# A change to a kernel

A Trainium2 kernel in raw Bass. Each change is traced through the code before it is run; then its result is given, and at the end why.

## The inputs

The reference program's inputs, by name, type and shape:

~~~text
x: float32 [6250, 128]
src: int32 [100000]
dst: int32 [100000]
edge_attr_16: float32 [100000, 16]
L0_gnn_Wk: float32 [128, 128]
L0_gnn_bk: float32 [128]
L0_gnn_Wq: float32 [128, 128]
L0_gnn_bq: float32 [128]
L0_gnn_Wv: float32 [128, 128]
L0_gnn_bv: float32 [128]
L0_gnn_Wa: float32 [128, 128]
L0_gnn_ba: float32 [128]
L0_gnn_rel_att: float32 [8, 16, 16]
L0_gnn_rel_msg: float32 [8, 16, 16]
L0_gnn_rel_pri: float32 [8]
L0_gnn_skip: float32 [1]
L1_gnn_We: float32 [16, 128]
L1_gnn_be: float32 [128]
L1_gnn_W1: float32 [4, 128, 128]
L1_gnn_b1: float32 [4, 128]
L1_gnn_W2: float32 [4, 128, 128]
L1_gnn_b2: float32 [4, 128]
L1_gnn_gamma: float32 [4, 128]
L1_gnn_beta: float32 [4, 128]
L2_gnn_W1: float32 [128, 128]
L2_gnn_b1: float32 [128]
L2_gnn_W2: float32 [128, 128]
L2_gnn_b2: float32 [128]
L3_gnn_W: float32 [128, 128]
L3_gnn_W_self: float32 [128, 128]
~~~

## The kernel

This version passes the check below. Parts that the changes do not touch are left out, as marked.

~~~python
# ... lines 1 to 4 stand in the diff
from concourse import mybir
def build_program(nc, t, out):
    f32, i32 = mybir.dt.float32, mybir.dt.int32
    ALU, ACT, AX = mybir.AluOpType, mybir.ActivationFunctionType, mybir.AxisListType
    ds = bass.ds
    P = 128
    N, D = t["x"].shape
    E, ED = t["edge_attr_16"].shape
    LAYERS = t["L1_gnn_W1"].shape[0]
    HEADS, DK = t["L0_gnn_rel_att"].shape[:2]
    J = 4
    CHUNK = J * P
    CHUNKS = -(-E // CHUNK)
    EP = CHUNKS * CHUNK
    WINDOWS = -(-N // P)
# ... lines 20 to 22 left out
    STEPS = CHUNKS + WINDOWS - 1
    LAST = STEPS
    assert STEPS % 2 == 0 and CHUNKS % 4 == 0 and WINDOWS % 2 == 1
    RING = 7
    GROUP = 7
# ... lines 28 to 30 left out
    AGGW = D + HEADS + 1
# ... lines 32 to 34 left out
    CHUNK_, SLOT_, WIN_, GROUP_, END_ = (0, 255), (8, 7), (11, 63), (17, 7), (20, 1)
    UNROLL = 4
    BEFORE = 1
    ROWS = 2 * UNROLL
    assert LAST % UNROLL == 0 and GROUP >= UNROLL
    assert CHUNKS <= 255 and RING <= 7 and WINDOWS < 63 and WINDOWS // GROUP < 8
    assert LAST + ROWS <= 2 * P
    HALVES = ((0, 4), (4, 7))
# ... lines 43 to 49 stand in the diff
            return ctx.enter_context(nc.sbuf_tensor(name, shape, dt))
        def pb(name, shape, dt=f32):
            return ctx.enter_context(nc.psum_tensor(name, shape, dt))
        def sem(name):
            return ctx.enter_context(nc.semaphore(name))
        def dram(name, shape, dt=f32):
            return nc.dram_tensor(name, shape, dt).ap()
        src_d = dram("src_padded", (2, EP), i32)
        attr_d = dram("edge_attr_padded", (EP, ED))
        dst_d = dram("dst_padded", (EP,))
        steps_d = dram("step_table_rows", (2 * P,), i32)
        kv_d = dram("kv_rows", (NP, 2 * D))
        tab_d = dram("node_rows", (2, NP, D))
        v_d = dram("value_rows_by_edge", (CHUNKS, P, J * D))
        score_d = dram("scores_by_edge", (EP * HEADS,))
# ... lines 65 to 70 stand in the diff
        sums = sb("sums", [P, max(WINDOWS * AGGW, kv_words)])
        agg = sums[:, 0:WINDOWS * AGGW].rearrange("p (w k) -> p w k", k=AGGW)
        kv_rows = sums[:, 0:kv_words].rearrange("p (s j d) -> p s j d", s=RING, j=J)
        score = sb("score", [P, CHUNKS, FH])
        q_res = sb("q_res", [P, WINDOWS + 1, D])
# ... lines 76 to 78 left out
        ring = rows[:, 0:RING * CHUNK].rearrange("p (s j d) -> p s j d", s=RING, j=J)
        dst_rows = rows[:, 0:RING * CHUNK].rearrange("p (s e) -> p s e", s=RING)
        vals = rows[:, :].rearrange("p (s j k) -> p s j k", s=RING, j=J)
# ... lines 82 to 87 stand in the diff
        gate = sb("gate", [P, 2, J, D])
        group_y = gate[:, :, :, :].rearrange("p u j d -> p (u j) d")[:, 0:GROUP]
        GROUP_WORDS = GROUP * D
        nodes = sb("nodes", [P, 3 * GROUP_WORDS])
# ... lines 92 to 96 left out
        self_t = score_words[:, GROUP_WORDS:2 * GROUP_WORDS]
        node_u = nodes[:, 0:2 * D].rearrange("p (u d) -> p u d", d=D)
        node_t = nodes[:, GROUP_WORDS:GROUP_WORDS + 2 * D].rearrange("p (u d) -> p u d", d=D)
# ... lines 100 to 105 stand in the diff
        group_nmr = sb("group_nmr", [P, GROUP])
# ... lines 107 to 130 left out
        ident = sb("ident", [P, P])
# ... lines 132 to 141 left out
        cf = sb("cf", [P, 3, 2])
        wf = sb("wf", [P, 3, 2])
        div = sb("div", [P, WINDOWS])
        div_i = sb("div_i", [P, WINDOWS], i32)
# ... lines 146 to 151 stand in the diff
        mv = sb("mv", [P, WINDOWS, 2])
# ... lines 153 to 180 left out
        ends = sb("ends", [P, 4, HEADS])
# ... lines 182 to 185 left out
        ps_seg = [pb("ps_seg0", [P, 512]), pb("ps_seg1", [P, 512])]
        ps_big = [pb("ps_big0", [P, 512]), pb("ps_big1", [P, 512])]
        seg_banks = lambda k: ps_seg + ps_big if isinstance(k, int) and k == 1 else ps_seg
        ps_t = [pb("ps_t0", [P, 512]), pb("ps_t1", [P, 512])]
        ps_mm = [pb("ps_mm0", [P, 512]), pb("ps_mm1", [P, 512])]
        numbers = ps_mm[0][:, 0:P]
# ... lines 192 to 199 left out
        lasts_spread = sem("lasts_spread")
# ... lines 201 to 206 stand in the diff
        w_turned = sem("w_turned")
# ... lines 208 to 217 left out
        h0_ready = sem("h0_ready")
# ... lines 219 to 221 left out
        qkv_kept = sem("qkv_kept")
        h0_kept = sem("h0_kept")
# ... lines 224 to 247 left out
        rows_ready = sem("rows_ready")
        onehot_ready = sem("onehot_ready")
# ... lines 250 to 255 left out
        segsum_ready = sem("segsum_ready")
        agg_added = sem("agg_added")
# ... lines 258 to 260 left out
        agg_cleared = sem("agg_cleared")
        agg_zeroed = sem("agg_zeroed")
        gates_added = sem("gates_added")
        msg_ready = sem("msg_ready")
# ... lines 265 to 270 left out
        node_turned = sem("node_turned")
# ... lines 272 to 274 left out
        node_mm2_ready = sem("node_mm2_ready")
# ... lines 276 to 297 left out
        LIN_PASS = CONV_PASS + 2
# ... lines 299 to 304 stand in the diff
        def wait_alone(eng, name, semaphore, value):
            eng.wait_ge(semaphore, value).then_inc(waits_alone[name], 1)
        def one_before(value, count):
            return nc.s_assert_within(value - 1, 0, count - 2, skip_runtime_bounds_check_because="it is inside an If of value != 0")
        class Chain:
            def __init__(self, eng, semaphore, base=0):
                self.eng, self.sem, self.base, self.n = eng, semaphore, base, 0
            def __call__(self, ins, alone=False):
                ins.then_inc(self.sem, 1)
                self.n += 1
                if alone:
                    wait_alone(self.eng, "dve", self.sem, self.base + self.n)
                else:
                    self.eng.wait_ge(self.sem, self.base + self.n)
        load_no = itertools.count()
        class StepRow:
            def __init__(self, rows, at):
                self.rows, self.at = rows, at
            def get(self, field, most, step=0):
                shift, mask = field
                value = (self.rows[self.at + step] >> shift) & mask
                return nc.s_assert_within(value, 0, most, skip_runtime_bounds_check_because="the table holds no more")
            def ends(self, step):
                return (self.rows[self.at + step] >> END_[0]) != 0
        def each_step(eng, name, body, after=None, buffers=2, behind=None, turns=(0, LAST // UNROLL)):
            def load_rows(first):
                regs = [eng.alloc_register(f"{name}_row{i}_{next(load_no)}") for i in range(ROWS)]
                eng.load(regs, steps[0:1, ds(first, ROWS)])
                return [eng.snap(r, donate=True) for r in regs], regs
            def make_turn(i):
                rows_, regs = load_rows(i * UNROLL)
                for n in range(UNROLL):
                    body(i * UNROLL + (n + 1), (n + 1) % buffers, i * (UNROLL // 2) + (n + 1) // 2, StepRow(rows_, n + 1 + BEFORE))
                    if behind is not None and n + 1 in behind:
                        turn_ = StepRow(rows_, UNROLL + BEFORE)
                        with eng.If(turn_.ends(-1 - UNROLL)):
                            behind[n + 1](turn_.get(GROUP_, GROUPS - 1, -1 - UNROLL))
                if after is not None:
                    after(i * UNROLL + UNROLL, StepRow(rows_, UNROLL + BEFORE))
                for r in regs:
                    eng.free_register(r)
            begin, end = turns
            if begin == 0:
                rows_, regs = load_rows(0)
                body(0, 0, 0, StepRow(rows_, BEFORE))
                for r in regs:
                    eng.free_register(r)
            if end - begin == 1:
                make_turn(begin)
            else:
                with engine_loop(eng, begin, end) as i:
# ... lines 356 to 361 stand in the diff
            with engine_loop(eng, 1, WINDOWS // 2) as i:
                body(i * 2, 0, i)
                body(i * 2 + 1, 1, i)
# ... lines 365 to 381 left out
        def is_first(s):
            return isinstance(s, int) and s == 0
# ... lines 384 to 418 left out
        def _(sp):
# ... lines 420 to 460 left out
            sp.dma_start(dst_ch[:, :].rearrange("p (c j) -> p c j", j=J),
                         dst_d.rearrange("(c p j) -> p c j", p=P, j=J)).then_inc(dst_ch_loaded, 16)
            sp.wait_ge(table_made, 1)
# ... lines 464 to 469 stand in the diff
                wait_alone(sp, "sp", qkv_kept, w + 1)
# ... lines 471 to 485 left out
            def load_free(first, count):
                regs = [sp.alloc_register(f"free_at{i}_{next(load_no)}") for i in range(count)]
                sp.load(regs, free_at[0:1, ds(first, count)])
                return [sp.snap(r, donate=True) & 255 for r in regs], regs
            def chunk_pass(k, kind, read_sem, read_base, table=0, also=None):
# ... lines 491 to 522 left out
                wait_alone(sp, "sp", read_sem, read_base)
# ... lines 524 to 535 left out
                def make_turn(turn, half, more=True):
                    early = 0 if isinstance(turn, int) and turn == 1 else 1
                    freed, regs = load_free(turn * RING - (RING + early), RING + early)
                    for r in range(RING):
                        if kind == "scores":
                            wait_alone(sp, "sp", read_sem, freed[early + r])
                            sp.wait_ge(spilled[r], turn * 16).then_inc(slot_free, 1)
                        elif gathers:
                            sp.wait_ge(read_sem, freed[early + r] + read_base).then_inc(slot_free, 1)
                        else:
                            wait_alone(sp, "sp", read_sem, freed[early + r] + read_base)
                        fill(turn * RING + r, r)
                        if kind == "scores":
                            follow(turn, r)
                            if r == 1 and early:
                                wait_alone(sp, "sp", score_added, freed[0])
                                store_scores(turn - 2)
                    if gathers and more:
                        load_idx(turn + 1, 1 - half)
                    for reg in regs:
                        sp.free_register(reg)
# ... lines 557 to 570 left out
            sp.wait_ge(score_added, N_STEP)
# ... lines 572 to 576 left out
            sp.wait_ge(exp_ready, HEADS)
# ... lines 578 to 584 stand in the diff
                one = lambda a: a[ds(l, 1)]
# ... lines 586 to 593 left out
            sp.wait_ge(gates_added, LAYERS * N_STEP)
# ... lines 595 to 599 left out
        def _(pool):
# ... lines 601 to 641 left out
            def gather_pass(k, table, gated=False):
                first = isinstance(k, int) and k == 0
# ... lines 644 to 651 left out
                def body(c, n, pair):
                    half, r = divmod(n, RING)
                    turn = pair * 2 + half
                    if r == 0:
                        pool.wait_ge(idx_loaded[half], (pairs_before + pair + 1) * 16)
                    wait_alone(pool, "pool", slot_free, before * RING + c + 1)
                    for j in range(J):
                        pool.indirect_dma_start(
                            target[:, r, j, :], None, table,
                            bass.IndirectOffsetOnAxis(ap=idx[:, half, r, j:j + 1], axis=0)).then_inc(rows_landed[r], 16)
                        if first:
                            if j == 0 and not (isinstance(c, int) and c < 2):
                                tell_rows((r - 2) % RING, turn if r >= 2 else turn - 1)
                        elif j == J - 2 and not is_first(c):
                            tell_rows((r - 1) % RING, turn if r >= 1 else turn - 1)
# ... lines 667 to 669 left out
            def keep_h(w, u, turn):
                pool.wait_ge(h0_ready, w + 1)
# ... lines 672 to 677 stand in the diff
                wait_alone(pool, "pool", values_landed[r], (turn + 1) * 16)
                nc.gpsimd.tensor_copy(vals[:, r, :, D:D + HEADS],
                                      score[:, ds(c, 1), :].rearrange("p c (j h) -> p (c j) h", h=HEADS))
                nc.gpsimd.tensor_tensor(
# ... lines 682 to 685 left out
                    op=ALU.mult).then_inc(weighted, 1)
# ... lines 687 to 696 left out
        def _(pe):
# ... lines 698 to 772 left out
            def sum_segments(k, s, u, row, width, rhs, ready, ready_at):
                if not (isinstance(k, int) and k == 1):
                    pe.wait_ge(onehot_ready, onehot_no(k, s))
                for sem_, at in zip(ready, ready_at):
                    pe.wait_ge(sem_, at)
                banks = seg_banks(k)
                if len(banks) > 2 and not (isinstance(s, int) and s < len(banks)):
                    pe.wait_ge(agg_added, s - 3)
                for j in range(J):
                    last = nc.tensor.matmul(banks[u % len(banks)][:, 0:width], onehots[:, u, j, :], rhs(j), start=j == 0, stop=j == J - 1)
                last.then_inc(segsum_ready, 1)
# ... lines 784 to 808 left out
            def attend(s, u, turn, row):
                slot = row.get(SLOT_, RING - 1)
                if u % 2 == 0:
                    pe.wait_ge(even_ready, turn + 1)
                else:
                    pe.wait_ge(onehot_ready, N_ONEHOT + turn + 1)
                sum_segments(1, s, u, row, COLS, lambda j: vals[:, ds(slot, 1), j, :].rearrange("p s k -> p (s k)"),
                             (weighted,), (row.get(CHUNK_, CHUNKS - 1) + 1,))
            pe.wait_ge(ones_set, 1)
            for turns in ((0, 1), (1, LAST // UNROLL)):
# ... lines 819 to 824 stand in the diff
                def layer_turn(g):
                    turn_group(n, g, halves_u)
                def layer_hidden(g):
# ... lines 828 to 831 left out
                                         start=True, stop=True).then_inc(node_mm1_ready, 1)
# ... lines 833 to 854 stand in the diff
                k = CONV_PASS + i_conv
                n_conv = sum_no(k)
                def conv_turn(g):
                    turn_group(n_conv, g, halves_u if i_conv < 2 else halves_u + halves_self)
                def conv_sum(g):
                    if i_conv < 2:
                        sum_products(n_conv, g, halves_u, lambda i: [(of_window(group_t, i), w_conv[:, i_conv, :])],
                                     lambda h: wait_alone(pe, "pe", node_t_ready, g * 2 + (n_conv * GROUPS * 2 + h + 2)))
                    else:
# ... lines 864 to 874 stand in the diff
        def _(act):
            act.sem_inc(node_t_ready, 1)
# ... lines 877 to 963 left out
            def copy_group(n, g, copies):
                for m, (to, bank, (a, b)) in enumerate(copies):
                    act.wait_ge(node_turned, (n * GROUPS + g) * 2 + (g * (len(copies) - 2) + (m + 2)))
                    nc.scalar.copy(to[:, a * P:b * P], bank[:, 0:(b - a) * P]).then_inc(node_t_ready, 1)
# ... lines 968 to 983 left out
            def finish_and_store(g):
# ... lines 985 to 991 left out
                act.sem_inc(deviation_used, 1)
# ... lines 993 to 996 left out
            act.sem_inc(deviation_used, 1)
            mark_even(1, 0, 0, 0)
            nc.scalar.copy(agg[:, :, :], zero_col[:, :].rearrange("p (a b) -> p a b", a=1)
                           .to_broadcast([P, WINDOWS, AGGW])).then_inc(agg_zeroed, 1)
            each_step(act, "act", mark, buffers=4, behind={2: lambda g: copy_group(0, g, copies_u), 3: attend_group})
            finish_and_store(GROUPS - 2)
# ... lines 1003 to 1008 stand in the diff
# ... lines 1009 to 1011 left out
                def layer_store(g):
# ... lines 1013 to 1024 stand in the diff
# ... lines 1025 to 1038 left out
        def _(dve):
# ... lines 1040 to 1121 left out
            def divide(x, by, quotient, remainder):
# ... lines 1123 to 1129 left out
                chain(V.scalar_tensor_tensor(remainder, whole, -float(by), x, ALU.mult, ALU.add))
            slot_f, group_f, end_f = (table_f[:, n, :] for n in range(3))
            divide(cf[:, 0, :], RING, None, slot_f)
# ... lines 1133 to 1138 stand in the diff
            chain(V.scalar_tensor_tensor(tabi[:, :], end_f, float(1 << SLOT_[0]), cf[:, 0, :], ALU.mult, ALU.add))
            dve.sem_inc(table_made, 1)
# ... lines 1141 to 1152 left out
            V.tensor_copy(b_qkv[:, 1:3, :].rearrange("p a d -> p (a d)"), ps_big[1][:, 0:2 * D]).then_inc(w_ready, 1)
# ... lines 1154 to 1240 left out
            V.tensor_copy(ends[:, 2, :], b_e[:, 0, :]).then_inc(ends_ready, 1)
# ... lines 1242 to 1252 left out
            for h in range(HEADS):
                chain(V.scalar_tensor_tensor(b_e[:, :, h], from_left, carry[:, 0, h:h + 1], b_e[:, :, h], ALU.add, ALU.max))
                chain(V.scalar_tensor_tensor(b_e[:, :, h], from_right, carry[:, 1, h:h + 1], b_e[:, :, h], ALU.add, ALU.max))
# ... lines 1256 to 1261 stand in the diff
                                       numbers.rearrange("p (a n) -> p a n", a=1).to_broadcast([P, J, P]),
# ... lines 1263 to 1296 stand in the diff
            def summed(h, banks=ps_t):
                first, end = HALVES[h]
                return banks[h][:, 0:(end - first) * D].rearrange("p (w d) -> p w d", d=D)
            def win(a, w, width=D):
                return a[:, ds(w, 1), 0:width].rearrange("p w d -> p (w d)")
# ... lines 1302 to 1322 left out
            OPS_NORM = OPS_STATISTICS + 1
# ... lines 1324 to 1329 stand in the diff
                                grp(agg, g).rearrange("p w (h d) -> p w h d", d=DK),
                                rden[:, :, :].rearrange("p w (h a) -> p w h a", a=1).to_broadcast([P, GROUP, HEADS, DK]),
                                ALU.mult).then_inc(node_in_ready, 1)
            def add_attention(g):
                wait_alone(dve, "dve", node_mm2_ready, g * 2 + 2)
# ... lines 1335 to 1339 left out
                dve.sem_inc(node_finished, 1)
# ... lines 1341 to 1354 left out
            dve.wait_ge(segsum_ready, sum_no(1) * N_STEP)
            def mark_ahead(s, u, row, n):
                mark_edges(1, s + n, (u + n) % 4, row.get(CHUNK_, CHUNKS - 1, n), row.get(WIN_, WINDOWS, n))
            def attend(s, u, turn, row):
                if is_first(s):
                    mark_ahead(s, u, row, 1)
                if u % 2 == 1:
# ... lines 1362 to 1368 stand in the diff
                with dve.If(row.ends(-1)):
                    g = row.get(GROUP_, GROUPS - 1, -1)
                    wait_alone(dve, "dve", node_turned, g * 2 + 1)
                    wait_alone(dve, "dve", agg_added, s)
                    start_attention(g)
            wait_alone(dve, "dve", agg_zeroed, 1)
# ... lines 1375 to 1380 stand in the diff
                k = l + L1_PASS
                def start_layer(g):
                    do = Chain(dve, group_chain[1], (l * GROUPS + g) * OPS_LAYER)
                    V.tensor_tensor(group_u, grp(h_res, g), grp(agg, g), ALU.add).then_inc(node_in_ready, 1)
# ... lines 1385 to 1387 left out
                def finish_layer(g):
# ... lines 1389 to 1392 left out
                    dve.sem_inc(node_finished, 1)
# ... lines 1394 to 1403 left out
                    with dve.If(l == LAYERS - 1):
# ... lines 1405 to 1407 left out
                        own(V.scalar_tensor_tensor(grp(h_res, g), group_y[:, :, :], 0.0, across(dinv[:, ds(g * GROUP, GROUP)]),
# ... lines 1409 to 1423 stand in the diff
                def start_conv(g):
                    if i < 2:
                        V.tensor_tensor(group_u, grp(h_res, g), grp(agg, g), ALU.add).then_inc(node_in_ready, 1)
# ... lines 1427 to 1429 left out
                def finish_conv(g):
                    do = Chain(dve, group_chain[2 + i], g * OPS_CONV[i])
                    if i == 2:
                        V.tensor_tensor(of_half(x_res, g, 0), of_half(x_res, g, 0), summed(0), ALU.add)
                        V.tensor_tensor(of_half(x_res, g, 1), of_half(x_res, g, 1), summed(1), ALU.add).then_inc(node_finished, 1)
                        wait_alone(dve, "dve", node_finished, sum_no(k) * GROUPS + g + 2)
                        dve.sem_inc(group_done, 1)
                    else:
# ... lines 1438 to 1442 left out
                        dve.sem_inc(node_finished, 1)
                        do(V.tensor_tensor(grp(h_res, g), grp(h_res, g), down(b_conv[:, i, :]), ALU.add), alone=True)
                        if i == 0:
                            V.scalar_tensor_tensor(grp(h_res, g), grp(h_res, g), 0.0, across(dinv[:, ds(g * GROUP, GROUP)]),
                                                   ALU.max, ALU.mult).then_inc(group_done, 1)
                        else:
                            do(V.scalar_tensor_tensor(grp(x_res, g), grp(h_res, g), 0.0, grp(x_res, g), ALU.max, ALU.add),
                               alone=True)
# ... lines 1451 to 1465 stand in the diff
        'L2_gnn_b1', 'L2_gnn_W2', 'L2_gnn_b2', 'L3_gnn_W', 'L3_gnn_W_self']
# ... lines 1467 to 1480 left out
~~~

## The check

Each version is built for the chip and then run in the instruction-level simulator with its race detector on. The run must end, and the outputs must be finite and agree with the reference within bounds. A version can fail by a data race, a semaphore race, a deadlock, NaN or inf, wrong values, a read of memory that it has not written, or a refusal by the build. The simulator fills memory that was never written with NaN and refuses most reads of bytes that still belong to an earlier tile. The race detector takes semaphore waits and drains, with what follows from them, as order. Queue order serves between TensorE's matmuls and transposes, except in the row-tile case below; on another engine it does not order a compute instruction's write after an earlier compute instruction's read, whatever the distance. It also counts as data races, when nothing orders them, two engines on one PSUM bank and 32-partition quadrant, reads included; two matmuls from different row tiles of one tiling mode into one bank and quadrant; and two Pool instructions in which different Q7 cores both read or both write the same 16 partitions, the cores being counted from each operand's start partition. A wait on an engine's compute instruction covers its earlier compute instructions. Most reads of SBUF or PSUM bytes last written under another tensor's name are refused, padding included.

## Change 1, to the kernel above

~~~diff
--- before.py
+++ after.py
@@ -1,4 +1,4 @@
-from contextlib import ExitStack
+from contextlib import ExitStack, contextmanager
 import itertools
 import numpy as np
 import concourse.bass as bass
@@ -43,7 +43,7 @@
     assert HALVES[-1][1] == GROUP
     N_ONEHOT = LAST + 2
     N_STEP = LAST + 1
-    N_AGG = LAST
+    N_AGG = LAST + 1
     ctx = ExitStack()
     with ctx:
         def sb(name, shape, dt=f32):
@@ -65,6 +65,8 @@
         weight_d = dram("weights_by_edge", (EP * HEADS,))
         attr_sorted_d = dram("edge_attr_sorted", (EP, ED))
         gate_d = dram("gates_by_edge", (CHUNKS, P, J * D))
+        words_d = dram("step_words_by_field", (5, 2 * P), i32)
+        away_d = dram("distances_by_step", (2 * P, CHUNK))
         x_res = sb("x_res", [P, WINDOWS, D])
         h_res = sb("h_res", [P, WINDOWS, D])
         kv_words = RING * J * 2 * D
@@ -82,6 +84,18 @@
         gates = q_res[:, :, :].rearrange("p w d -> p (w d)")[:, 0:RING * J * D]\
             .rearrange("p (s j d) -> p s j d", s=RING, j=J)
         assert D == P
+        SUM_, SLOTS_, COUNT_, ENDS_, ENDED_ = range(5)
+        TURNS_ = LAST // UNROLL
+        SUM_WORDS, ROW_WORDS = 8, 12
+        q_flat = q_res[:, :, :].rearrange("p w d -> p (w d)")
+        away_at = RING * J * D
+        sum_words_at = away_at + (LAST + 2) * J
+        row_words_at = sum_words_at + TURNS_ * SUM_WORDS
+        assert row_words_at + TURNS_ * ROW_WORDS <= (WINDOWS + 1) * D
+        away = q_flat[:, away_at:sum_words_at]
+        sum_words = q_flat[0:1, sum_words_at:row_words_at].bitcast(i32).rearrange("a (i n) -> a i n", n=SUM_WORDS)
+        row_words = q_flat[0:1, row_words_at:row_words_at + TURNS_ * ROW_WORDS].bitcast(i32)\
+            .rearrange("a (i n) -> a i n", n=ROW_WORDS)
         onehots = sb("onehots", [P, 4, J, P])
         onehot, msg = onehots[:, 0:2], onehots[:, 2:4]
         onehot_t = onehot
@@ -100,6 +114,8 @@
         w_qkv = nodes[:, 2 * D:5 * D].rearrange("p (a d) -> p a d", d=D)
         b_qkv = nodes[:, GROUP_WORDS + 2 * D:GROUP_WORDS + 5 * D].rearrange("p (a d) -> p a d", d=D)
         dst_flat = nodes[:, 2 * GROUP_WORDS:2 * GROUP_WORDS + FLAT]
+        away_rows = nodes[:, 0:2 * CHUNK].rearrange("p (g e) -> p g e", g=2)
+        assert 2 * CHUNK <= 2 * GROUP_WORDS
         prod = msg[:, 0, :, 0:D]
         part = sb("part", [P, 2, FH])
         apart = sb("apart", [P, 2, J])
@@ -146,6 +162,9 @@
         table_f = sb("table_f", [P, 3, 2])
         pos_f = sb("pos_f", [P, 3, 2])
         tabi = sb("tabi", [P, 2], i32)
+        word = sb("word", [P, 5, 2], i32)
+        chunk_of = sb("chunk_of", [P, 2], i32)
+        base_of = sb("base_of", [P, 2])
         steps = sb("steps", [1, 2 * P], i32)
         ones_row = sb("ones_row", [P, P])
         stats = sb("stats", [P, WINDOWS, 6])
@@ -201,6 +220,13 @@
         table_made = sem("table_made")
         table_stored = sem("table_stored")
         steps_loaded = sem("steps_loaded")
+        words_made = sem("words_made")
+        words_stored = sem("words_stored")
+        words_loaded = sem("words_loaded")
+        away_fetched = sem("away_fetched")
+        away_made = sem("away_made")
+        away_stored = sem("away_stored")
+        away_loaded = sem("away_loaded")
         cleared = sem("cleared")
         params_loaded = sem("params_loaded")
         x_loaded = sem("x_loaded")
@@ -299,6 +325,7 @@
         GATE_TURNS = CHUNKS // UNROLL
         assert CHUNKS % UNROLL == 0 and UNROLL % 2 == 0 and GATE_TURNS < LAST // UNROLL
         sum_no = lambda k: k - 1
+        WORD_LOADS = 11
         N_ODD = LAST // 2 + 1
         onehot_no = lambda k, s: k * N_ONEHOT + s + (1 if isinstance(k, int) and k == 0 else N_ODD - N_ONEHOT + 1)
         GROUPS = WINDOWS // GROUP
@@ -356,6 +383,29 @@
                     make_turn(i)
         def engine_loop(eng, first, end):
             return eng.Fori(first, end)
+        def each_turn(eng, name, table, columns, body, turns=(0, LAST // UNROLL)):
+            def make_turn(i):
+                regs = [eng.alloc_register(f"{name}_word{n}_{next(load_no)}") for n in range(columns.stop - columns.start)]
+                eng.load(regs, table[0:1, ds(i, 1), columns].rearrange("a i n -> a (i n)"))
+                body(i, [eng.snap(r, donate=True) for r in regs])
+                for r in regs:
+                    eng.free_register(r)
+            begin, end = turns
+            if end - begin == 1:
+                make_turn(begin)
+            else:
+                with engine_loop(eng, begin, end) as i:
+                    make_turn(i)
+        @contextmanager
+        def clamped(eng, words, least, most):
+            regs = [eng.alloc_register(f"clamped{n}_{next(load_no)}") for n in range(len(words))]
+            for r, value in zip(regs, words):
+                eng.reg_alu(r, value, least, ALU.max)
+            yield [up_to(eng.snap(r, donate=True), most) for r in regs]
+            for r in regs:
+                eng.free_register(r)
+        def up_to(value, most):
+            return nc.s_assert_within(value, 0, most, skip_runtime_bounds_check_because="the table holds no more")
         def each_window(eng, body):
             body(0, 0, 0)
             body(1, 1, 0)
@@ -464,6 +514,8 @@
             sp.dma_start(steps_d.rearrange("(g p) -> p g", p=P), tabi[:, :]).then_inc(table_stored, 16)
             sp.wait_ge(table_stored, 16)
             sp.dma_start(steps[0:1, :], steps_d.rearrange("(a s) -> a s", a=1)).then_inc(steps_loaded, 16)
+            sp.wait_ge(words_made, 1)
+            sp.dma_start(words_d.rearrange("f (g p) -> p f g", p=P), word[:, :, :]).then_inc(words_stored, 16)
             sp.dma_start(tab_d[1].rearrange("(p w) d -> p (w d)", p=P),
                          score[:, :, :].rearrange("p c k -> p (c k)")[:, 0:WINDOWS * D]).then_inc(table_cleared, 16)
             def store_kv(w, u, turn):
@@ -578,7 +630,31 @@
             sp.dma_start(flat(weight_d), scan_a).then_inc(weights_stored, 16)
             sp.wait_ge(weights_stored, 16)
             sp.dma_start(score[:, 0:RING, :], by_chunk(weight_d)[:, 0:RING, :]).then_inc(first_weights_loaded, 16)
+            def load_words():
+                sp.wait_ge(away_made, 2)
+                sp.dma_start(away_d.rearrange("(g p) e -> p g e", p=P), away_rows[:, :, :]).then_inc(away_stored, 16)
+                sp.wait_ge(words_stored, 16)
+                by_turn = lambda field, first, count: words_d[field:field + 1, first:first + LAST]\
+                    .rearrange("a (i n) -> a i n", n=UNROLL)[:, :, 0:count]
+                for to, source in (
+                    (sum_words[0:1, :, 0:4], by_turn(SUM_, BEFORE, 4)),
+                    (sum_words[0:1, :, 4:5], by_turn(ENDS_, 0, 1)),
+                    (sum_words[0:1, :, 5:6], by_turn(ENDED_, 0, 1)),
+                    (sum_words[0:1, :, 6:7], by_turn(ENDS_, UNROLL, 1)),
+                    (sum_words[0:1, :, 7:8], by_turn(ENDED_, UNROLL, 1)),
+                    (row_words[0:1, :, 0:4], by_turn(SLOTS_, BEFORE + 1, 4)),
+                    (row_words[0:1, :, 4:5], by_turn(SLOTS_, BEFORE + 1 + UNROLL, 1)),
+                    (row_words[0:1, :, 5:9], by_turn(COUNT_, BEFORE + 1, 4)),
+                    (row_words[0:1, :, 9:10], by_turn(COUNT_, BEFORE + 1 + UNROLL, 1)),
+                    (row_words[0:1, :, 10:11], by_turn(ENDS_, 0, 1)),
+                    (row_words[0:1, :, 11:12], by_turn(ENDED_, 0, 1)),
+                ):
+                    sp.dma_start(to, source).then_inc(words_loaded, 16)
+                sp.wait_ge(away_stored, 16)
+                sp.dma_start(away.rearrange("p (s j) -> p s j", j=J),
+                             away_d[BEFORE:BEFORE + LAST + 2, :].rearrange("s (p j) -> p s j", j=J)).then_inc(away_loaded, 16)
             def load_weights():
+                load_words()
                 sp.dma_start(score[:, RING:CHUNKS, :], by_chunk(weight_d)[:, RING:CHUNKS, :]).then_inc(weights_loaded, 16)
             chunk_pass(1, "values", segsum_ready, 0, also=load_weights)
             def layer_loads(l):
@@ -672,6 +748,11 @@
                 nc.gpsimd.tensor_copy(h_res[:, ds(w, 1), :], node_u[:, u:u + 1, :]).then_inc(h0_kept, 1)
             each_window(pool, keep_h)
             gather_pass(0, kv_d)
+            pool.wait_ge(words_made, 1)
+            pool.wait_ge(qkv_kept, WINDOWS)
+            for g in range(2):
+                pool.indirect_dma_start(away_rows[:, g, :], None, dst_d.rearrange("(c e) -> c e", e=CHUNK),
+                                        bass.IndirectOffsetOnAxis(ap=chunk_of[:, g:g + 1], axis=0)).then_inc(away_fetched, 16)
             pool.wait_ge(first_weights_loaded, 16)
             nc.gpsimd.memset(vals[:, :, :, D + HEADS:COLS], 1.0).then_inc(ones_set, 1)
             def weigh(c, r, turn):
@@ -819,6 +900,9 @@
                 each_step(pe, "pe", attend, buffers=4, behind={1: attend_turn, 2: attend_sum}, turns=turns)
             attend_turn(GROUPS - 1)
             attend_sum(GROUPS - 1)
+            pe.wait_ge(words_loaded, 16 * WORD_LOADS)
+            def chunk_words(tile_, slot, first, count):
+                return tile_.rearrange("p s j d -> p (s j d)")[:, ds(slot + first, count)]
             with pe.Fori(0, LAYERS) as l:
                 k = l + L1_PASS
                 n = l + 1
@@ -833,22 +917,53 @@
                 def layer_sum(g):
                     sum_products(n, g, halves_u, lambda i: [(of_window(group_h, i), w2[:, :])],
                                  lambda h: wait_alone(pe, "pe", node_h_ready, (l * GROUPS + g) * 2 + (h + 1)))
-                def add_gates(s, c, slot, u):
-                    pe.wait_ge(rows_ready, c + sum_no(k) * CHUNKS + 1)
-                    if is_first(s):
-                        wait_alone(pe, "pe", msg_ready, l * N_STEP)
+                add_base = pe.snap(l * N_STEP)
+                def add_gates(slot, u, marked):
+                    for source in (gates, ring):
+                        pe.lower_ap(chunk_words(source, slot, 0, CHUNK))
                     for n, source in enumerate((gates, ring)):
-                        last = nc.tensor.matmul(ps_big[u][:, :], ident[:, :],
-                                                source[:, ds(slot, 1), :, :].rearrange("p s j d -> p (s j d)"),
+                        if n == 1:
+                            pe.wait_ge(onehot_ready, marked)
+                        last = nc.tensor.matmul(ps_big[u][:, :], ident[:, :], chunk_words(source, slot, 0, CHUNK),
                                                 start=n == 0, stop=n == 1)
                     last.then_inc(gates_added, 1)
-                add_gates(0, 0, 0, 0)
-                def edge_layer(s, u, turn, row):
-                    if not (isinstance(s, int) and s == LAST):
-                        add_gates(s + 1, row.get(CHUNK_, CHUNKS - 1, 1), row.get(SLOT_, RING - 1, 1), 1 - u)
-                    sum_segments(k, s, u, row, D, lambda j: msg[:, u, j, 0:D], (msg_ready,), (l * N_STEP + s + 1,))
-                for turns in ((0, LAST // UNROLL - 1), (LAST // UNROLL - 1, LAST // UNROLL)):
-                    each_step(pe, "pe", edge_layer, behind={1: layer_turn, 2: layer_hidden, 3: layer_sum}, turns=turns)
+                def sum_messages(u, told):
+                    pe.wait_ge(msg_ready, told)
+                    for j in range(J):
+                        last = nc.tensor.matmul(ps_seg[u][:, 0:D], onehots[:, u, j, :], msg[:, u, j, 0:D],
+                                                start=j == 0, stop=j == J - 1)
+                    last.then_inc(segsum_ready, 1)
+                row_base = pe.snap(sum_no(k) * CHUNKS)
+                mark_base = pe.snap(onehot_no(k, 0))
+                pe.wait_ge(rows_ready, row_base + 1)
+                wait_alone(pe, "pe", msg_ready, add_base)
+                add_gates(0, 0, mark_base)
+                def first_step(i, words):
+                    with clamped(pe, words[5:6], 1, CHUNKS) as counts:
+                        pe.wait_ge(rows_ready, row_base + counts[0])
+                        add_gates(up_to(words[0], (RING - 1) * CHUNK), 1, mark_base)
+                    sum_messages(0, add_base + 1)
+                each_turn(pe, "pe", row_words, slice(0, 8), first_step, (0, 1))
+                def layer_steps(i, words, more):
+                    told = [pe.compute_val(i * UNROLL + add_base + (n + 1)) for n in range(1, UNROLL + 1)]
+                    marked = [pe.compute_val(i * UNROLL + mark_base + n) for n in range(1, UNROLL + 1)]
+                    steps_to = UNROLL if more else UNROLL - 1
+                    with clamped(pe, words[6:6 + steps_to], 1, CHUNKS) as counts:
+                        landed = [pe.compute_val(row_base + c) for c in counts]
+                    for n in range(1, UNROLL + 1):
+                        u = n % 2
+                        if more or n < UNROLL:
+                            pe.wait_ge(rows_ready, landed[n - 1])
+                            add_gates(up_to(words[n], (RING - 1) * CHUNK), 1 - u, marked[n - 1])
+                        else:
+                            wait_alone(pe, "pe", onehot_ready, marked[n - 1])
+                        sum_messages(u, told[n - 1])
+                        part = {1: layer_turn, 2: layer_hidden, 3: layer_sum}.get(n)
+                        if part is not None:
+                            with pe.If(words[10] != 0), clamped(pe, words[11:12], 0, GROUPS - 1) as group:
+                                part(group[0])
+                for begin, end, more in ((0, TURNS_ - 1, True), (TURNS_ - 1, TURNS_, False)):
+                    each_turn(pe, "pe", row_words, slice(0, 12), lambda i, words: layer_steps(i, words, more), (begin, end))
                 for part in (layer_turn, layer_hidden, layer_sum):
                     part(GROUPS - 1)
             for i_conv in range(3):
@@ -864,11 +979,29 @@
                         sum_products(n_conv, g, halves_u, lambda i: [(of_window(group_t, i), w_conv[:, 2, :]),
                                                                     (of_window(self_t, i), w_conv[:, 3, :])],
                                      lambda h: wait_alone(pe, "pe", node_t_ready, g * 4 + (n_conv * GROUPS * 2 + h + 4)))
-                def convolve(s, u, turn, row):
-                    slot = row.get(SLOT_, RING - 1)
-                    sum_segments(k, s, u, row, D, lambda j: ring[:, ds(slot, 1), j, :].rearrange("p s d -> p (s d)"),
-                                 (), ())
-                each_step(pe, "pe", convolve, behind={1: conv_turn, 2: conv_sum})
+                def sum_rows(slot, u, marked):
+                    pe.wait_ge(onehot_ready, marked)
+                    for j in range(J):
+                        last = nc.tensor.matmul(ps_seg[u][:, 0:D], onehots[:, u, j, :], chunk_words(ring, slot, j * D, D),
+                                                start=j == 0, stop=j == J - 1)
+                    last.then_inc(segsum_ready, 1)
+                pe.wait_ge(rows_ready, n_conv * CHUNKS + 1)
+                sum_rows(0, 0, onehot_no(k, 0))
+                def conv_steps(i, words):
+                    marked = [pe.compute_val(i * UNROLL + onehot_no(k, n)) for n in range(1, UNROLL + 1)]
+                    with clamped(pe, words[5:5 + UNROLL], 1, CHUNKS) as counts:
+                        landed = [pe.compute_val(c + n_conv * CHUNKS) for c in counts]
+                    for n in range(1, UNROLL + 1):
+                        slot = up_to(words[n - 1], (RING - 1) * CHUNK)
+                        pe.wait_ge(rows_ready, landed[n - 1])
+                        for j in range(J):
+                            pe.lower_ap(chunk_words(ring, slot, j * D, D))
+                        sum_rows(slot, n % 2, marked[n - 1])
+                        part = {1: conv_turn, 2: conv_sum}.get(n)
+                        if part is not None:
+                            with pe.If(words[10] != 0), clamped(pe, words[11:12], 0, GROUPS - 1) as group:
+                                part(group[0])
+                each_turn(pe, "pe", row_words, slice(0, 12), conv_steps)
                 conv_turn(GROUPS - 1)
                 conv_sum(GROUPS - 1)
         @block.scalar
@@ -1003,6 +1136,7 @@
             copy_group(0, GROUPS - 1, copies_u)
             finish_and_store(GROUPS - 1)
             nc.scalar.activation(silu_of_zero[:, 1:2], zero_col[:, :], ACT.Silu)
+            act.wait_ge(words_loaded, 16 * WORD_LOADS)
             with act.Fori(0, LAYERS) as l:
                 def hidden(g):
                     for h, (a, b) in enumerate(HALVES):
@@ -1013,12 +1147,23 @@
                     hidden(g)
                     with act.If(g != 0):
                         store_group(l + 1, one_before(g, GROUPS), (l + 1) & 1)
-                def relu(s, u, turn, row):
-                    wait_alone(act, "act", segsum_ready, s + (l + 1) * N_STEP - (0 if is_first(s) else 1))
-                    act.wait_ge(gates_added, l * N_STEP + s + 1)
+                add_base = act.snap(l * N_STEP)
+                def relu(u, added):
+                    act.wait_ge(gates_added, added)
                     nc.scalar.activation(msg[:, u, :, 0:D], ps_big[u][:, :].rearrange("p (j d) -> p j d", d=D), ACT.Relu)\
                         .then_inc(msg_ready, 1)
-                each_step(act, "act", relu, behind={2: lambda g: copy_group(l + 1, g, copies_u), 3: layer_store})
+                def relu_steps(i, words):
+                    added = [act.compute_val(i * UNROLL + add_base + (n + 1)) for n in range(1, UNROLL + 1)]
+                    for n in range(1, UNROLL + 1):
+                        relu(n % 2, added[n - 1])
+                        if n == 2:
+                            with act.If(words[0] != 0), clamped(act, words[1:2], 0, GROUPS - 1) as group:
+                                copy_group(l + 1, group[0], copies_u)
+                        if n == 3:
+                            with act.If(words[0] != 0), clamped(act, words[1:2], 0, GROUPS - 1) as group:
+                                layer_store(group[0])
+                relu(0, add_base + 1)
+                each_turn(act, "act", row_words, slice(10, 12), relu_steps)
                 copy_group(l + 1, GROUPS - 1, copies_u)
                 hidden(GROUPS - 1)
                 store_group(l + 1, GROUPS - 2, (l + 1) & 1)
@@ -1133,6 +1278,14 @@
             for v, group in ((1, end_f), (2, group_f)):
                 divide(wf[:, v, :], GROUP, group, pos_f[:, v, :])
             chain(V.tensor_tensor(end_f, end_f, group_f, ALU.subtract))
+            V.tensor_scalar(word[:, SUM_, :], wf[:, 0, :], float(AGGW), None, ALU.mult)
+            V.tensor_scalar(word[:, SLOTS_, :], slot_f, float(CHUNK), None, ALU.mult)
+            V.tensor_scalar(word[:, COUNT_, :], cf[:, 0, :], 1.0, None, ALU.add)
+            V.tensor_copy(word[:, ENDS_, :], end_f)
+            V.tensor_copy(chunk_of[:, :], cf[:, 0, :])
+            V.tensor_scalar(base_of[:, :], wf[:, 0, :], float(P), None, ALU.mult)
+            V.tensor_copy(word[:, ENDED_, :], group_f).then_inc(words_made, 1)
+            dve.wait_ge(words_made, 1)
             chain(V.scalar_tensor_tensor(end_f, end_f, float(1 << END_[0] - GROUP_[0]), group_f, ALU.mult, ALU.add))
             chain(V.scalar_tensor_tensor(end_f, end_f, float(1 << GROUP_[0] - WIN_[0]), wf[:, 0, :], ALU.mult, ALU.add))
             chain(V.scalar_tensor_tensor(end_f, end_f, float(1 << WIN_[0] - SLOT_[0]), slot_f, ALU.mult, ALU.add))
@@ -1256,6 +1409,10 @@
                 V.tensor_tensor(a_e[:, :, h], score_e[:, :, h], b_e[:, :, h], ALU.subtract).then_inc(shifted, 1)
             dve.wait_ge(shifted, HEADS)
             add_skip(EARLY, GROUPS)
+            dve.wait_ge(away_fetched, 32)
+            for g in range(2):
+                V.tensor_scalar(away_rows[:, g, :], away_rows[:, g, :], base_of[:, g:g + 1], None, ALU.subtract)\
+                    .then_inc(away_made, 1)
             chain(V.tensor_copy(numbers, iota_f[:, :]))
             def mark_edges(k, s, u, c, w):
                 V.scalar_tensor_tensor(onehots[:, u, :, :],
@@ -1263,34 +1420,42 @@
                                        win_base[:, ds(w, 1)],
                                        dst_of(c).rearrange("p (j a) -> p j a", a=1).to_broadcast([P, J, P]),
                                        ALU.add, ALU.is_equal).then_inc(onehot_ready, 1)
-            def begin_pass(k):
-                dve.wait_ge(segsum_ready, sum_no(k) * N_STEP)
-                wait_alone(dve, "dve", agg_cleared, sum_no(k) * GROUPS)
-                if isinstance(k, int):
-                    dve.wait_ge(rows_ready, sum_no(k) * CHUNKS + 1)
-                mark_edges(k, 0, 0, 0, 0)
-            def mark_next(k, s, u, row):
-                if isinstance(k, int):
-                    dve.wait_ge(rows_ready, row.get(CHUNK_, CHUNKS - 1, 1) + (sum_no(k) * CHUNKS + 1))
-                mark_edges(k, s + 1, 1 - u, row.get(CHUNK_, CHUNKS - 1, 1), row.get(WIN_, WINDOWS, 1))
-            def add_previous(k, s, u, row, width):
-                dve.wait_ge(agg_added, s - 1 + sum_no(k) * N_AGG)
-                mine = win(agg, row.get(WIN_, WINDOWS - 1, -1), width)
-                V.tensor_tensor(mine, mine, seg_banks(k)[(u - 1) % len(seg_banks(k))][:, 0:width], ALU.add).then_inc(agg_added, 1)
-            def update_groups(k, start, finish, halves=2):
-                n = sum_no(k)
+            def mark_step(at, u):
+                V.scalar_tensor_tensor(onehots[:, u, :, :],
+                                       numbers.rearrange("p (a n) -> p a n", a=1).to_broadcast([P, J, P]), 0.0,
+                                       away[:, ds(at, J)].rearrange("p (j a) -> p j a", a=1).to_broadcast([P, J, P]),
+                                       ALU.add, ALU.is_equal).then_inc(onehot_ready, 1)
+            def sum_pass(k, start, finish, halves=2):
+                n_ = sum_no(k)
+                base = dve.snap(n_ * N_STEP)
+                wait_alone(dve, "dve", agg_cleared, n_ * GROUPS)
+                dve.wait_ge(segsum_ready, base)
+                mark_step(0, 0)
+                mark_step(J, 1)
                 def end_group(g):
-                    wait_alone(dve, "dve", node_mm2_ready, (n * GROUPS + g) * 2 + 2)
+                    wait_alone(dve, "dve", node_mm2_ready, (n_ * GROUPS + g) * 2 + 2)
                     finish(g)
-                def after(s, row):
-                    with dve.If(row.ends(-1 - UNROLL)):
-                        end_group(row.get(GROUP_, GROUPS - 1, -1 - UNROLL))
-                    with dve.If(row.ends(-1)):
-                        g = row.get(GROUP_, GROUPS - 1, -1)
-                        wait_alone(dve, "dve", node_turned, (n * GROUPS + g) * 2 + (g * (halves - 2) + 1))
-                        wait_alone(dve, "dve", agg_added, s + n * N_AGG)
+                def steps_of(i, words):
+                    upto = [dve.compute_val(i * UNROLL + base + n) for n in range(UNROLL + 1)]
+                    for n in range(1, UNROLL + 1):
+                        mine = sums[:, ds(up_to(words[n - 1], (WINDOWS - 1) * AGGW), D)]
+                        at = i * (UNROLL * J) + (n + 1) * J
+                        dve.wait_ge(agg_added, upto[n - 1])
+                        dve.lower_ap(mine)
+                        dve.lower_ap(away[:, ds(at, J)])
+                        dve.wait_ge(segsum_ready, upto[n])
+                        V.tensor_tensor(mine, mine, ps_seg[(n - 1) % 2][:, 0:D], ALU.add).then_inc(agg_added, 1)
+                        mark_step(at, (n + 1) % 2)
+                    with dve.If(words[4] != 0), clamped(dve, words[5:6], 0, GROUPS - 1) as group:
+                        end_group(group[0])
+                    with dve.If(words[6] != 0), clamped(dve, words[7:8], 0, GROUPS - 1) as group:
+                        g = group[0]
+                        wait_alone(dve, "dve", node_turned, (n_ * GROUPS + g) * 2 + (g * (halves - 2) + 1))
+                        wait_alone(dve, "dve", agg_added, upto[UNROLL])
                         start(g)
-                return after, lambda: end_group(GROUPS - 1)
+                each_turn(dve, "dve", sum_words, slice(0, 8), steps_of)
+                end_group(GROUPS - 1)
+                dve.sem_inc(agg_added, 1)
             def of_half(a, g, h):
                 first, end = HALVES[h]
                 return a[:, ds(g * GROUP + first, end - first), :]
@@ -1324,6 +1489,7 @@
             OPS_ATT = 1 + OPS_STATISTICS
             def start_attention(g):
                 do = Chain(dve, att_chain, g * 2)
+                wait_alone(dve, "dve", away_stored, 16)
                 do(V.tensor_scalar(rden[:, :, :], agg[:, ds(g * GROUP, GROUP), D:D + HEADS], 1e-30, None, ALU.max), alone=True)
                 do(V.reciprocal(rden[:, :, :], rden[:, :, :]), alone=True)
                 V.tensor_tensor(group_u.rearrange("p w (h d) -> p w h d", d=DK),
@@ -1362,7 +1528,9 @@
                     mark_ahead(s, u, row, 2)
                 if not is_first(s):
                     dve.wait_ge(segsum_ready, s)
-                    add_previous(1, s, u, row, AGGW)
+                    dve.wait_ge(agg_added, s - 1)
+                    mine = win(agg, row.get(WIN_, WINDOWS - 1, -1), AGGW)
+                    V.tensor_tensor(mine, mine, seg_banks(1)[(u - 1) % len(seg_banks(1))][:, 0:AGGW], ALU.add).then_inc(agg_added, 1)
             def after_attend(s, row):
                 with dve.If(row.ends(-1 - UNROLL)):
                     finish_attention(row.get(GROUP_, GROUPS - 1, -1 - UNROLL))
@@ -1375,6 +1543,9 @@
             each_step(dve, "dve", attend, after_attend, buffers=4, behind={3: add_attention})
             add_attention(GROUPS - 1)
             finish_attention(GROUPS - 1)
+            dve.sem_inc(agg_added, 1)
+            dve.wait_ge(words_loaded, 16 * WORD_LOADS)
+            dve.wait_ge(away_loaded, 16)
             inverse_root(chain, dinv[:, :], agg[:, :, D + HEADS], 1.0, root_all[:, 0, :], root_all[:, 1, :])
             OPS_LAYER, OPS_RESIDUAL = OPS_STATISTICS + 4, 1 + OPS_NORM + 1
             with dve.Fori(0, LAYERS) as l:
@@ -1409,15 +1580,7 @@
                                                    ALU.max, ALU.mult), alone=True)
                         assert own.n == OPS_RESIDUAL
                     dve.sem_inc(group_done, 1)
-                begin_pass(k)
-                def edge_layer(s, u, turn, row):
-                    dve.wait_ge(segsum_ready, sum_no(k) * N_STEP + s)
-                    if not is_first(s):
-                        add_previous(k, s, u, row, D)
-                    mark_next(k, s, u, row)
-                after, end_last = update_groups(k, start_layer, finish_layer)
-                each_step(dve, "dve", edge_layer, after)
-                end_last()
+                sum_pass(k, start_layer, finish_layer)
             OPS_CONV = (2, 3 + OPS_NORM, 0)
             for i in range(3):
                 k = CONV_PASS + i
@@ -1451,15 +1614,7 @@
                             normalise(do, x_res, g)
                             V.tensor_scalar(grp(h_res, g), group_y[:, :, :], 0.0, None, ALU.max).then_inc(group_done, 1)
                     assert do.n == OPS_CONV[i]
-                begin_pass(k)
-                def convolve(s, u, turn, row):
-                    dve.wait_ge(segsum_ready, sum_no(k) * N_STEP + s)
-                    if not is_first(s):
-                        add_previous(k, s, u, row, D)
-                    mark_next(k, s, u, row)
-                after, end_last = update_groups(k, start_conv, finish_conv, 2 if i < 2 else 4)
-                each_step(dve, "dve", convolve, after)
-                end_last()
+                sum_pass(k, start_conv, finish_conv, 2 if i < 2 else 4)
 _INS = ['x', 'src', 'dst', 'edge_attr_16', 'L0_gnn_Wk', 'L0_gnn_bk', 'L0_gnn_Wq', 'L0_gnn_bq', 'L0_gnn_Wv', 'L0_gnn_bv',
         'L0_gnn_Wa', 'L0_gnn_ba', 'L0_gnn_rel_att', 'L0_gnn_rel_msg', 'L0_gnn_rel_pri', 'L0_gnn_skip', 'L1_gnn_We',
         'L1_gnn_be', 'L1_gnn_W1', 'L1_gnn_b1', 'L1_gnn_W2', 'L1_gnn_b2', 'L1_gnn_gamma', 'L1_gnn_beta', 'L2_gnn_W1',
~~~

### Trace

1. The diff, hunk by hunk:
- Import: adds `contextmanager`.
- `N_AGG` becomes `LAST + 1`.
- DRAM: `words_d`, `away_d`.
- `q_res` tail: views `away`, `sum_words`, `row_words`.
- `nodes`: view `away_rows`, words 0 to 1023.
- Small tiles `word`, `chunk_of`, `base_of`, and seven semaphores.
- Helpers: `WORD_LOADS`, `each_turn`, `clamped`, `up_to`.
- SP: stores `word`; `load_words` stores `away_rows` and loads eleven word groups plus `away`.
- Pool: two indirect DMAs into `away_rows`.
- PE: layer and conv passes rewritten (`ps_big`, `ps_seg`, `gates_added`, `segsum_ready`).
- ACT: `relu` loses its `segsum_ready` wait.
- DVE: word production, the `base_of` subtraction, `sum_pass` replacing `begin_pass`/`update_groups`, one extra `agg_added` per pass, and an `away_stored` wait.

2. Word production. The `V.*` ops read `end_f`, `group_f`, `slot_f` after chained waits. The last one increments `words_made`, and `dve.wait_ge(words_made, 1)` precedes the next write of `end_f`. That wait also covers the earlier reads and the writes of `chunk_of` and `base_of`. SP waits `words_made` before storing.

3. Column alignment. Table index is step + `BEFORE`. `row_words` columns 0 to 3 start at index 4i+2, so they hold the slots of steps 4i+1 to 4i+4, and column 4 holds step 4i+5. Counts follow in 5 to 9. Columns 10 and 11 start at index 4i, which is where the old `-1 - UNROLL` pointed. `sum_words` 0 to 3 start at index 4i+1, the windows of steps 4i to 4i+3; the old add at step s used index s. Columns 6 and 7 sit at 4i+4, the old `-1`. The largest source end is LAST+6, inside 2P because LAST+8 <= 2P. The loads number 4+7 = 11 = `WORD_LOADS`.

4. `away`. Row s is `dst - 128*w`, and `mark_step` compares `numbers + 0` with it, the same test as before on exact small integers. Last read: i = T-1, n = 4 gives `at` = 4(LAST+1), ending at 4(LAST+2), the view's exact end. The `(p j)` split equals that of `dst_ch`.

5. Onehot counts. Formerly 1 + (LAST+1); now two marks plus LAST, again LAST+2 = `N_ONEHOT`. `mark_base + s` therefore still names step s.

6. Does DVE overwrite a onehot that PE still reads? Trip n marks step n+1 after `segsum_ready >= base + n`, so step n-1, the previous user of that buffer, has been summed. At pass start both buffers follow `segsum_ready >= base`, which includes step LAST. This holds.

7. `ps_seg`. `sum_messages` for step n follows mark n. That mark was issued in trip n-1 after the add of step n-2 from the same bank. Waiting on the mark covers the add. Step 1 needs only mark 1, which follows every add of the previous pass. DVE adds step n-1 only after its sum, while PE's next write goes to the other bank. No bank meets two engines.

8. `ps_big` and `gates_added`. PE order is add 0, add 1, sum 0, add 2, sum 1, and so on. Add 2 writes `ps_big[0]`, read by relu 0; sum 0 already waited `add_base + 1`. In a middle trip add n+1 comes after sum n-1, which waited relu n-1. At a new layer `wait_alone(pe, "pe", msg_ready, add_base)` covers relu LAST. After pass 1, DVE read `ps_big` for steps LAST-2 and LAST-1; the last `start_attention` waits `agg_added` s, and PE's turn of that group follows it. Adds per layer: 2 + LAST - 1 = LAST+1; relus LAST+1. The final turn omits the add and waits on the mark itself.

9. Removed ACT wait: can relu s overwrite `msg[:, s%2]` while sum s-2 reads it? Sum s-2 is issued before add s on PE, and ACT waits for add s. A wait on PE's instruction covers its earlier ones, and the Trainium skill's TensorE page states that matmuls complete in program order. The order is kept.

10. `agg_added`. Each pass gives LAST adds plus `sem_inc`, so bases are multiples of N_STEP, matching `segsum_ready`. Could the sequencer's increment stand in for an unfinished add? The last group's `start` waits `upto[UNROLL]` = base + LAST before it, and pass 1 waits `agg_added` s likewise. Read-modify-write on one window waits `upto[n-1]`, the preceding add.

11. Removed `rows_ready` waits on DVE in the conv passes. PE now waits `rows_ready` with `landed`, step 4i+1 using words[5]. DVE's `finish_conv` writes `h_res` only after `node_mm2_ready`, downstream of PE sums that waited for the rows, so the stores feeding those gathers stay ordered. The chunk count COUNT = chunk + 1 equals the old value.

12. `away_rows` traffic. DVE waits 32 on `away_fetched`, SP waits `away_made` 2, and `start_attention` waits `away_stored` before writing `group_u`. Pool issues the fetch after gather pass 0, and the DVE wait comes after the scores, so no cycle appears. `away_loaded` and `words_loaded` are waited on by their readers. The destination in `q_res` is past `gates`, under the same tensor name; SP has waited `score_added` N_STEP before it.

13. Does the fetch overwrite `nodes` bytes still being read? It covers `node_u`, `w_qkv` and part of `node_t`. `qkv_kept` WINDOWS covers the projection's PE reads. Pool's own `keep_h` copies of the last two windows also read `node_u`. Their `h0_kept` is not waited on by Pool in printed lines, and queue order alone does not order this. Whether another wait in the gather chain implies it lies in left-out lines. This remains open. The indices in `chunk_of` at index 0 and beyond LAST+2 come from unprinted lines as well.

14. Legality. Integer outputs from fp32 tensor_scalar in SBUF are ordinary. `mark_step` has one PSUM tensor input, and `sum_pass` one. Matmul outputs are 512 or 128 fp32 columns in a single bank. New tiles total 56 bytes per partition. PE holds about 12 loaded words, 12 computed values and a few bases at once; the register limit is not printed.

15. Weighing. The rewritten counts and buffer hand-overs all balance. The riskiest new access is the fetch into `away_rows`, closed in the printed lines by `pool.wait_ge(qkv_kept, WINDOWS)` for the projection and by `away_stored` for the attention, with the `keep_h` reads unproven. If it failed, a data race there would be the likeliest first failure, then a register or semaphore shortage at build. The forecast is a pass.

Verdict before the run: it passes the check (chance of passing: 73 in 100).

### Result

The version failed with a data race.

~~~text
RaceCondition: Single-core race (core 0)
WRITE(nodes) without proper synchronization with prior op READ(nodes) which is Pool instruction #73, but this WRITE is only synchronized with Pool instructions through #71. The current op is SDMA packets on SWDGE queue 0 (qPoolDynamic) engines 0,1,2,3,4,5,6,7,8,9,10,11,12,13,14,15 (#784 on engine 0).
Prior Instruction I-2317 :  PL TensorCopy wait:S[h0_ready]>=49 out=[dt.float32@h_res_set+6144:[[6272, 128], [1, 128]]] in=[dt.float32@nodes_set:[[2688, 128], [1, 128]]]  update:S[h0_kept]++1
Current Instruction I-2969 :  PL DMACopy out=[dt.float32@nodes_set:[[2688, 128], [1, 512]]] in=[dt.float32@dst_padded_set:[[512, 196], [1, 512]], dt.int32@chunk_of_set:[[2, 128], [1, 1]], R[Pool_last_index_2967]] queue=qPoolDynamic mode=Copy oob_is_err=True cce_op=AluOpType.bypass single_packet=False ant_dge_precooked=False  update:S[away_fetched]+=16
~~~

## Trying a fix

Step 13 found this read. I-2317 is the `keep_h` copy that waits `h0_ready` >= 49 and increments `h0_kept`; as Pool #73 it lies past the covered #71 when I-2969, the fetch, writes `nodes`. Pool must await `h0_kept` at `WINDOWS` before both fetches.

~~~diff
--- before.py
+++ after.py
@@ -750,4 +750,5 @@
             gather_pass(0, kv_d)
             pool.wait_ge(words_made, 1)
+            pool.wait_ge(h0_kept, WINDOWS)
             pool.wait_ge(qkv_kept, WINDOWS)
             for g in range(2):
~~~

Each `keep_h` call adds one to `h0_kept`, so the full count puts every Pool copy out of `node_u` before either indirect DMA. The copies stand earlier in Pool's own stream, so the wait adds no cycle, and no later increment is printed. The remaining risk is a second fault hidden by this one: another access to `nodes`, the rewritten passes, or the register supply. The balanced counts favour a pass. Chance of passing: 74 in 100.

The patched version passed the check.

The pass confirms that waiting for all `h0_kept` increments cures the reported race; the patched version was not run on a chip. Every Pool copy must end before the fetch may overwrite its source, so no needed overlap is lost and the new tables and fetch stay whole. That the count reaches `WINDOWS` rests partly on left-out lines of `each_window`, though the run ended and so bears it out.

## Why change 1 failed

By the stated check, Pool's queue order does not order a write after an earlier compute instruction's read. Before the change no printed Pool DMA wrote `nodes`, so the printed lines needed no such order for `keep_h`.

For the chip, the Trainium skill's GPSIMD page says consecutive Pool instructions are no barrier between Q7 cores. All of gather pass 0 (196 chunks times 4 DMAs) lies between, so actual harm is unlikely and not shown by any run.

The trace in hindsight. Step 13 found the exact pair, then left it open, supposing that a wait in the gather chain might imply the order. Step 15 forecast a pass over it.

The printed code pointed the other way. The change puts two waits in front of the fetch, and neither is on `h0_kept`. The waits shown in `gather_pass` are on `idx_loaded` and `slot_free`, about index loads and ring slots. No later window refills the buffers of the last two copies, so no printed refill has to wait for them either.

Step 15 rightly limited `qkv_kept` to the projection. Step 3 split the loads wrongly as 4+7: the list has five into `sum_words` and six into `row_words`, though the total of 11 is right. Among the deciding counts, those of steps 5, 8 and 10 hold: LAST+2 marks, LAST+1 gate additions per layer, and N_STEP increments of `agg_added` per pass.

To carry over. When a change lays a new DMA destination over a reused buffer, list every earlier reader and writer of those words, the issuing engine's own included. The DMA should follow a wait or an explicit drain that covers the last access of each, directly or through what follows from other waits. A suspected pair for which no printed wait or drain gives that order should weigh heavily in the forecast.
